# A change to a kernel

A Trainium2 kernel in raw Bass. Each change is traced through the code before it is run; then its result is given, and at the end why.

## The inputs

From the reference program:

~~~python
kernel_name = 'mk_seq_preln_d2_jaxref_r8_13ab1d'
~~~

The reference program's inputs, by name, type and shape:

~~~text
L0_attn_q: float32 [4, 256, 512]
L0_attn_w_qkv: float32 [6144, 512]
L0_attn_w_dense: float32 [512, 4096]
L0_ffn_A: float32 [64, 16, 512]
L0_ffn_B: float32 [64, 512, 16]
L0_ffn_Wr: float32 [64, 512]
L1_attn_Wq: float32 [4096, 512]
L1_attn_Wk: float32 [1024, 512]
L1_attn_Wv: float32 [1024, 512]
L1_attn_Wo: float32 [512, 4096]
L1_attn_q_norm_w: float32 [128]
L1_attn_k_norm_w: float32 [128]
L1_ffn_gate_q: int32 [1792, 512]
L1_ffn_gate_absmax: float32 [14336]
L1_ffn_up_q: int32 [1792, 512]
L1_ffn_up_absmax: float32 [14336]
L1_ffn_down_q: int32 [512, 1792]
L1_ffn_down_absmax: float32 [14336]
~~~

## The kernel

This version passes the check below. Parts that the changes do not touch are left out, as marked.

~~~python
import numpy as np
import concourse.bass as bass
from concourse import mybir
from contextlib import ExitStack
F32 = mybir.dt.float32
F32R = mybir.dt.float32r
I32 = mybir.dt.int32
ALU = mybir.AluOpType
ACT = mybir.ActivationFunctionType
AX = mybir.AxisListType
P = 128
BATCH, SEQ, D = 4, 256, 512
TOK = BATCH * SEQ
NT = TOK // P
DC = D // P
HALF = 512
GROUPS, HEADS = 8, 4
HD = 128
EXPERTS, RANK, TOPK = 64, 16, 16
ER = EXPERTS * RANK
# ... lines 21 to 36 left out
def nf4_lines():
# ... lines 38 to 49 left out
    for sign, first in ((1, 8), (1, 10), (1, 12), (1, 14), (-1, 0), (-1, 2), (-1, 4), (-1, 6)):
        ends = [(q - 7, np.float32(sign) * NF4[q]) for q in (first, first + 1)]
        found = None
        for scale in near(ends[1][1] - ends[0][1], 60):
            for bias in near(float(ends[0][1]) - ends[0][0] * float(scale), 60):
                if all(fused(q, scale, bias) == v for q, v in ends):
                    both = all(in_two(q, scale, bias) == v for q, v in ends)
# ... lines 57 to 120 left out
def norm_begin(batches, who):
    s = [("norm_stats", batches), ("norm_root", batches, who)]
    return s + ([("norm_write", batches[0], "dve")] if who == "dve" else [])
# ... lines 124 to 164 left out
        before = self.last[bank]
# ... lines 166 to 180 left out
def build(nc, x_in, w_attn, w_dense, lora_a, lora_wr, lora_b, norm_w, codes, absmax, kept, out):
    with ExitStack() as ctx:
        def sem(name):
            return ctx.enter_context(nc.semaphore(name))
        def sb(name, shape, dt=F32, scope=ctx):
            return scope.enter_context(nc.sbuf_tensor(name, shape, dt))
# ... lines 187 to 195 left out
        xt_hi = sb("xt_hi", [P, DC, TOK], F32R)
        xt_lo = sb("xt_lo", [P, DC, TOK], F32R)
        ident = sb("ident", [P, P])
        xn = sb("xn", [P, 2, D])
        scores1 = psum("scores1", [P, HEADS, SEQ])
        scores0 = psum("scores0", [P, HEADS, P])
        turned = psum("turned", [P, 3, HEADS, P])
# ... lines 203 to 230 left out
        s_pool = sem("s_pool")
# ... lines 232 to 236 left out
        def mm3(o, l_hi, l_lo, r_hi, r_lo, start=True, stop=True):
            nc.tensor.matmul(o, l_lo, r_hi, start=start, stop=False)
            nc.tensor.matmul(o, l_hi, r_lo, start=False, stop=False)
            return nc.tensor.matmul(o, l_hi, r_hi, start=False, stop=stop)
        def as_f32(ap):
            return ap.bitcast(F32)
# ... lines 243 to 249 left out
        def dve_link(ins):
            ins.then_inc(s_dve, 1)
            dve_chain.up()
            nc.vector.wait_ge(s_dve, dve_chain.value())
        def pool_link(ins):
            ins.then_inc(s_pool, 1)
            pool_chain.up()
            nc.gpsimd.wait_ge(s_pool, pool_chain.value())
# ... lines 258 to 290 left out
        def dve_ring_free(ins):
            ins.then_inc(s_ring_free, 1)
        s_var = sem("s_var")
# ... lines 294 to 318 left out
        def dve_norm_write(b):
            for t in (2 * b, 2 * b + 1):
                nc.vector.tensor_scalar(xn_of(t), x[:, t, :], mv[:, t, 0:1], rstd[:, t:t + 1],
                                  ALU.subtract, ALU.mult).then_inc(s_xn if xn_last[0] is None else s_xn_last, 1)
        def dve_norm(dve, step):
# ... lines 324 to 326 left out
            elif step[0] == "norm_root" and step[2] in ("dve", "all"):
                dve.wait_ge(s_var, dve_vars.value())
                norm_root(nc.vector, dve_link, step[1])
                if step[2] == "all":
                    tiles = slice(2 * step[1][0], 2 * step[1][-1] + 2)
                    nc.vector.scalar_tensor_tensor(shift[:, tiles], mv[:, tiles, 0], -1.0, rstd[:, tiles], ALU.mult,
                                                   ALU.mult).then_inc(s_shift, 1)
            elif step[0] == "norm_write" and step[2] == "dve":
                dve_norm_write(step[1])
            elif step[0] in ("norm_turn", "norm_tile"):
                dve_norm_turn(dve, step)
        def pool_norm(pool, step):
            if step[0] == "norm_stats":
                pool_vars.up()
            elif step[0] == "norm_root" and step[2] == "pool":
# ... lines 342 to 345 left out
                nc.gpsimd.tensor_scalar(shift[:, tiles], shift[:, tiles], -1.0, 0.0, ALU.mult,
                                        ALU.add).then_inc(s_shift, 1)
            elif step[0] in ("norm_turn", "norm_tile"):
# ... lines 349 to 372 left out
            elif step[0] in ("norm_turn", "norm_tile"):
# ... lines 374 to 395 left out
        ones = sb("ones", [P, 32])
# ... lines 397 to 418 left out
        def pool_centre(pool, count, par, code):
            pool.wait_ge(s_codes[par], 48 * count)
            hold(nc.gpsimd)
            nc.gpsimd.tensor_scalar(code[:, par, :], code[:, par, :].bitcast(I32), -7.0, 1.0, ALU.add,
                                    ALU.mult).then_inc(s_centred, 1)
# ... lines 424 to 436 left out
        def pool_value(pool, j, par, lv, deq, am):
# ... lines 438 to 440 left out
            nc.gpsimd.tensor_tensor(deq[:, par, :], deq[:, par, :], am[:, par, :], ALU.mult).then_inc(s_deq, 1)
        RING_TURN = [2 * WT + 2 + 2 * BATCH, 2 * WT + 2 * BATCH + 2 + 2 + 2]
        def split_steps(pool, dst_hi, dst_lo, src, sem_done):
            hold(nc.gpsimd)
            pool_link(nc.gpsimd.tensor_scalar(dst_hi, src, 1.0, 0.0, ALU.mult, ALU.add))
            nc.gpsimd.tensor_tensor(dst_lo, src, as_f32(dst_hi), ALU.subtract).then_inc(sem_done, 1)
        ROWS = HEADS + 1
        behind_first, behind_second = {}, {}
        def attention(layer, scope):
# ... lines 450 to 510 left out
            def act_lead(act, step):
# ... lines 512 to 516 left out
                elif step[0] == "lead_turn":
                    for t in step[1]:
                        act.wait_ge(s_lead_turn, t + 1)
                        nc.scalar.copy(xt_hi[:, :, t * P:(t + 1) * P],
                                       lead_bank(t).rearrange("p (c q) -> p c q", c=DC)).then_inc(s_lead_hi, 1)
            def dve_lead(dve, step):
                if step[0] == "lead_write" and step[1] == "dve":
                    for t in step[2]:
                        nc.vector.tensor_scalar(lv[:, t, :], x[:, t, :], mv[:, t, 0:1], rstd[:, t:t + 1],
                                                ALU.subtract, ALU.mult).then_inc(s_lead_dve, 1)
                elif step[0] == "lead_turn":
                    for t in step[1]:
                        at = slice(t * P, (t + 1) * P)
                        dve.wait_ge(s_lead_hi, t + 1)
                        nc.vector.tensor_tensor(xt_lo[:, :, at], lead_bank(t).rearrange("p (c q) -> p c q", c=DC),
                                                as_f32(xt_hi[:, :, at]), ALU.subtract).then_inc(s_lead_lo, 1)
            def pe_weights(pe, X, g, ahead, b):
                if rms and b is None:
                    pe.wait_ge(s_w, WT * (GROUPS + 1))
                else:
                    pe.wait_ge(s_w, WT * (GROUPS * layer + g + ahead) + REFILL[layer].index(X) + 1)
            def pe_steps(pe, steps, g, b):
                n = None if b is None else S0 + 4 * g + b
                pe_ring.last = [pe_ring.n] * 3
                for step in steps:
# ... lines 542 to 545 left out
                    elif step[0] == "tile":
                        _, X, half, ahead = step
# ... lines 548 to 554 left out
                        cols = slice(half * HALF, (half + 1) * HALF)
# ... lines 556 to 572 left out
                    elif step[0] in ("norm_turn", "norm_tile"):
# ... lines 574 to 656 left out
            def act_steps(act, steps, g, b):
                n = None if b is None else S0 + 4 * g + b
                for step in steps:
# ... lines 660 to 665 left out
                    elif step[0] == "pt_split":
                        for j in range(3):
                            act.wait_ge(s_turned, 3 * (n - 1) + j + 1)
                            nc.scalar.copy(pt_hi[:, j, :, :], turned[:, j, :, :]).then_inc(s_pt_hi, 1)
# ... lines 670 to 680 left out
                    elif step[0] == "pv":
                        for k in range(2):
                            act.wait_ge(s_pv, 2 * (n - 1) + k + 1)
                            nc.scalar.copy(ot_hi[:, k, :, :], turned[:, k, :, :]).then_inc(s_ot_hi, 1)
                    elif step[0] == "tile":
                        _, X, half, ahead = step
                        tile = act_ring_tile(act)
                        tile_b = tile.rearrange("p (b s) -> p b s", b=2)
                        cols = slice(half * HALF, (half + 1) * HALF)
                        if X == V:
                            continue
                        if rms:
                            nc.scalar.activation(sq[:, X - Q0, :], tile, ACT.Square).then_inc(s_sq, 1)
# ... lines 694 to 713 left out
                    elif step[0] == "k_norm":
                        half = step[1]
                        cols = slice(half * HALF, (half + 1) * HALF)
# ... lines 717 to 728 left out
            def dve_steps(dve, steps, g, b):
                n = None if b is None else S0 + 4 * g + b
                for step in steps:
# ... lines 732 to 737 left out
                    elif step[0] == "pt_split":
                        for j in range(3):
                            dve.wait_ge(s_pt_hi, 3 * (n - 1) + j + 1)
                            nc.vector.tensor_tensor(pt_lo[:, j, :, :], turned[:, j, :, :],
                                                    as_f32(pt_hi[:, j, :, :]), ALU.subtract).then_inc(s_pt_lo, 1)
# ... lines 743 to 762 left out
                    elif step[0] == "max":
# ... lines 764 to 766 left out
                        if rms:
                            ins = nc.vector.tensor_tensor(bias[:, k, :], negmax[:, k, :],
                                                          root[:, of // 2, 2 * (of % 2) + k, 0:HEADS], ALU.mult)
                        else:
                            ins = nc.vector.tensor_scalar(bias[:, k, :], negmax[:, k, :], SCALE, None, ALU.mult)
                        ins.then_inc(s_max, 1)
                    elif step[0] == "normalise":
                        k = step[1]
                        pr, width = ((p0, P), (p1, SEQ))[k]
                        dve.wait_ge(s_exp, 2 * n + k + 1)
                        dve_link(nc.vector.reciprocal(rsum[:, k, :], sums[:, k, :]))
                        nc.vector.tensor_tensor(pr[:, :, :], pr[:, :, :],
                                                rsum[:, k, :].unsqueeze(2).to_broadcast([P, HEADS, width]),
                                                ALU.mult).then_inc(s_prob, 1)
                    elif step[0] == "pv":
                        for k in range(2):
                            dve.wait_ge(s_ot_hi, 2 * (n - 1) + k + 1)
                            nc.vector.tensor_tensor(ot_lo[:, k, :, :], turned[:, k, :, :],
                                                    as_f32(ot_hi[:, k, :, :]), ALU.subtract).then_inc(s_ot_lo, 1)
                    elif step[0] == "out":
                        tile = dve_ring_tile(dve)
                        t = 2 * ((b - 1) % 4) + step[1]
                        dve_ring_free(nc.vector.tensor_tensor(x[:, t, :], x[:, t, :], tile, ALU.add))
                    elif step[0] == "tile":
                        _, X, half, ahead = step
                        cols = slice(half * HALF, (half + 1) * HALF)
                        if X == V:
                            tile = dve_ring_tile(dve)
                            dve_ring_free(nc.vector.tensor_copy(vt[:, :], tile))
                        else:
                            tile = dve_ring_tile(dve, after_hi=True)
                            hi, lo = (kt_hi[:, cols], kt_lo[:, cols]) if X == K else \
                                (qt_hi[:, X - Q0, cols], qt_lo[:, X - Q0, cols])
                            dve_ring_free(nc.vector.tensor_tensor(lo, tile, as_f32(hi), ALU.subtract))
                    elif step[0] == "v_turn":
                        tile = dve_ring_tile(dve, after_hi=True, side=True)
                        at = slice(4 * step[1], 4 * step[1] + 4)
                        dve_ring_free(nc.vector.tensor_tensor(
                            v_lo[:, at, :], tile.rearrange("p (t d) -> p t d", d=HD), as_f32(v_hi[:, at, :]),
                            ALU.subtract))
                    elif step[0] == "kv":
                        _, j, half, ahead = step
                        tile = dve_ring_tile(dve, after_hi=True).rearrange("p (t x d) -> p t x d", t=2, x=2)
                        at = slice(2 * j, 2 * j + 2)
                        nc.vector.tensor_scalar(ms[:, at, HEADS], k_sum[:, at], 1.0 / HD, RMS_EPS, ALU.mult, ALU.add)
                        nc.vector.tensor_copy(k_tok[:, at, :], tile[:, :, 0, :])
                        at = slice(4 * half + 2 * j, 4 * half + 2 * j + 2)
                        dve_ring_free(nc.vector.tensor_tensor(v_lo[:, at, :], tile[:, :, 1, :],
                                                              as_f32(v_hi[:, at, :]), ALU.subtract))
                    elif step[0] == "q_rms":
                        tile = dve_ring_tile(dve, side=True)
                        dve_ring_free(nc.vector.tensor_copy(sumsq[:, step[1], :], tile))
                    elif step[0] == "q_rms_turn":
                        tile, half = dve_ring_tile(dve, side=True), step[1]
                        dve_ring_free(nc.vector.tensor_scalar(
                            ms[:, :, 0:HEADS], tile.rearrange("p (t h r) -> p t h r", h=HEADS, r=32)[:, :, :, 0],
                            1.0 / HD, RMS_EPS, ALU.mult, ALU.add))
                        dve_ms[0] = dve_ring.n
                    elif step[0] == "roots":
                        half = step[1]
                        dve.wait_ge(s_ring_free, dve_ring.turns + dve_ms[0])
                        roots(nc.vector, dve_link, root[:, half, :, :], ms[:, :, :], ms_tmp[:, :, :])
                        nc.vector.tensor_tensor(k_tok[:, :, :], k_tok[:, :, :],
                                                root[:, half, :, HEADS:ROWS].to_broadcast([P, HALF // P, HD]),
                                                ALU.mult).then_inc(s_k_scaled, 1)
                        dve_link(nc.vector.reciprocal(ms[:, :, :], root[:, half, :, :]))
# ... lines 833 to 836 left out
                        nc.vector.tensor_tensor(q_slope[:, half, :, :], ms[:, :, 0:HEADS],
                                                of_group.unsqueeze(1).to_broadcast([P, HALF // P, HEADS]),
                                                ALU.mult).then_inc(s_roots, 1)
                        dve.wait_ge(s_roots, dve_roots.value())
                    elif step[0] == "k_norm":
                        cols = slice(step[1] * HALF, (step[1] + 1) * HALF)
                        tile = dve_ring_tile(dve, after_hi=True, side=True)
                        dve_ring_free(nc.vector.scalar_tensor_tensor(kt_lo[:, cols], tile, norm_cols[:, 2:3],
                                                                     as_f32(kt_hi[:, cols]), ALU.mult, ALU.subtract))
# ... lines 846 to 848 left out
            def held(b, X):
                return rms and (b is None or lead2[0] or b == 3 and X in (Q0, Q1, Q2))
            pool_roots = Tally()
            def pool_steps(pool, steps, g, b, refill=True, final=False):
                if b is None and rms:
                    pool_roots.up()
                for step in steps:
# ... lines 856 to 863 left out
                    if step[0] == "tile":
                        _, X, half, ahead = step
                        if half == 1 and refill and not held(b, X):
                            pool.wait_ge(s_ring_full, pool_ring.value())
                            pool_split_w(pool, X, REFILL[layer].index(X))
                    elif step[0] == "kv" and step[1:3] == (1, 1) and refill and not held(b, K):
                        pool.wait_ge(s_ring_full, pool_ring.value())
                        for X in (K, V):
                            pool_split_w(pool, X, REFILL[layer].index(X))
# ... lines 873 to 896 left out
            def sp_steps(sp, steps, g, b, refill=True, final=False):
                for step in steps:
                    if step[0] == "tile" and step[2] == 1 and refill and not held(b, step[1]):
                        sp_load_w(sp, step[1], GROUPS * layer + g + step[3] + 1, REFILL[layer].index(step[1]))
                    elif step[0] == "kv" and step[1:3] == (1, 1) and refill and not held(b, K):
                        for X in (K, V):
                            sp_load_w(sp, X, GROUPS * layer + g + step[3] + 1, REFILL[layer].index(X))
# ... lines 904 to 945 left out
            def pool(eng):
                if layer == 0:
                    nc.gpsimd.memset(deq[:, :, :], 0.0).then_inc(s_kept, 32)
                    eng.wait_ge(s_lead_dve, 3)
                    for X in range(WT):
                        pool_split_w(eng, X, X)
# ... lines 952 to 956 left out
            def sp(eng):
                if layer == 0:
                    for X in range(WT):
                        sp_load_w(eng, X, 0, X)
# ... lines 961 to 964 left out
        def pool_split_w(pool, X, at):
# ... lines 966 to 968 left out
            split_steps(pool, w_hi[:, X, :, :], w_lo[:, X, :, :],
                        w_raw[:, at % 3, :].rearrange("p (c d) -> p c d", c=DC), s_w)
# ... lines 971 to 976 left out
        def sp_load_w(sp, X, group, at):
# ... lines 978 to 981 left out
            sp.dma_start(w_raw[:, at % 3, :], w_attn[group, X, :, :]).then_inc(s_w_raw[at % 3], 16)
        def sp_load_wd(sp, group):
            for h in range(HEADS):
                if not (isinstance(sp_wd.turns, int) and sp_wd.n < 2):
                    sp.wait_ge(s_wd, sp_wd.value() - 1)
                sp_wd.up()
                sp.dma_start(wd_raw[:, h % 2, :], w_dense[group, h, :, :]).then_inc(s_wd_raw[h % 2], 16)
# ... lines 989 to 994 stand in the diff
        s_gate_exp = sem("s_gate_exp")
        s_gates = sem("s_gates")
        s_gates_turned = sem("s_gates_turned")
        s_gates_hi = sem("s_gates_hi")
        s_gates_lo = sem("s_gates_lo")
        s_ranks = sem("s_ranks")
        s_ranks_out = sem("s_ranks_out")
        s_spread_gates = sem("s_spread_gates")
        s_gated = sem("s_gated")
        s_gated_hi = sem("s_gated_hi")
        s_gated_lo = sem("s_gated_lo")
# ... lines 1006 to 1046 stand in the diff
            gated = [tuple(w[:, :, :].rearrange("p h d -> p (h d)").rearrange("p (c q) -> p c q", q=SEQ)
                           for w in (wd_hi, wd_lo))]
            gated.append(tuple(sb(f"gated_{name}", [P, EC, SEQ], F32R, scope) for name in ("hi", "lo")))
            rank_banks = [scores1[:, 0:2, :], scores1[:, 2:4, :]]
            gate_banks = [turned[:, k, :, :].rearrange("p a b -> p (a b)").rearrange("p (c q) -> p c q", q=SEQ)
                          for k in (1, 2)]
            def piece(step):
                p = step[1]
# ... lines 1055 to 1062 stand in the diff
                eng.dma_start(a_raw[:, :, 0:EXPERTS], lora_wr).then_inc(s_lora_raw[0], 16)
                eng.dma_start(a_raw[:, :, EXPERTS:AW], lora_a).then_inc(s_lora_raw[0], 16)
                eng.wait_ge(s_split, UNITS + 1)
                eng.dma_start(b_raw, lora_b).then_inc(s_lora_raw[1], 16)
            scores_at, out_at = [0], [0]
            def pe_steps(eng, steps):
                for step in steps:
                    b = step[1] if len(step) > 1 else None
                    if step[0] == "scores":
                        tokens = slice(b * SEQ, (b + 1) * SEQ)
                        tile = pe_ring_bank(eng)
                        if b == 0:
# ... lines 1075 to 1091 stand in the diff
                        n = UNITS * b + u
                        tokens = slice(b * SEQ, (b + 1) * SEQ)
                        if n < UNITS:
                            eng.wait_ge(s_split, u + 2)
# ... lines 1096 to 1102 stand in the diff
                                          stop=c == DC - 1)
                        ins.then_inc(s_ranks, 1)
                    elif step[0] == "turn_gates":
                        eng.wait_ge(s_gates, b + 1)
# ... lines 1107 to 1113 stand in the diff
                        n = UNITS * b + u
                        if n == 0:
                            eng.wait_ge(s_spread, 1)
                        eng.wait_ge(s_gates_lo, b + 1)
                        if n >= 2:
# ... lines 1119 to 1128 stand in the diff
                            eng.wait_ge(s_split, 2 * UNITS + 1)
                        eng.wait_ge(s_gated_lo, UNITS * (b + 1))
                        for t in range(2):
                            tile = pe_ring_bank(eng)
                            at = slice(t * P, (t + 1) * P)
                            for c in range(EC):
                                ins = mm3(tile, gated[b % 2][0][:, c, at], gated[b % 2][1][:, c, at], b_hi[:, c, :],
                                          b_lo[:, c, :], start=c == 0, stop=c == EC - 1)
                            pe_ring_done(ins)
                    elif step[0] == "norm_turn":
                        pe_norm_turn(eng, step)
            def act_steps(eng, steps):
                for step in steps:
                    b = step[1] if len(step) > 1 else None
                    if step[0] in ("split_a", "split_b"):
                        raw, hi, _, landed, count = piece(step)
                        if count == 1:
                            eng.wait_ge(s_scores, GROUPS * BATCH)
                        eng.wait_ge(landed, 32 if landed is s_lora_raw[0] else 16)
                        nc.scalar.copy(hi, raw).then_inc(s_split_hi, 1)
                    elif step[0] == "scores":
                        act_ring.take()
                    elif step[0] == "router":
                        eng.wait_ge(s_top, b + 1)
# ... lines 1153 to 1159 stand in the diff
                        n = UNITS * b + step[2]
                        eng.wait_ge(s_ranks, n + 1)
                        if n == UNITS // 2:
                            eng.wait_ge(s_spread, 1)
                        if b:
                            eng.wait_ge(s_gated_lo, n - UNITS + 1)
                        nc.scalar.copy(ranks[:, 2 * step[2]:2 * step[2] + 2, :],
                                       rank_banks[step[2] % 2]).then_inc(s_ranks_out, 1)
                    elif step[0] == "turn_gates":
# ... lines 1169 to 1176 stand in the diff
                        if b and step[2] == 0:
                            eng.wait_ge(s_ring_full, out_at[0])
                        if b == 1 and step[2] == 0:
                            eng.wait_ge(s_split, 2 * UNITS + 1)
                        at = slice(2 * step[2], 2 * step[2] + 2)
                        nc.scalar.copy(gated[b % 2][0][:, at, :], ranks[:, at, :]).then_inc(s_gated_hi, 1)
                    elif step[0] == "out":
                        act_ring.take()
                        act_ring.take()
                        out_at[0] = act_ring.n
                    elif step[0] in NORM_STEPS:
                        act_norm(eng, step)
            def pool_steps(eng, steps):
# ... lines 1190 to 1202 stand in the diff
                        hi, lo = gated[step[1] % 2]
                        nc.gpsimd.tensor_tensor(lo[:, at, :], ranks[:, at, :], as_f32(hi[:, at, :]),
                                                ALU.subtract).then_inc(s_gated_lo, 1)
                    elif step[0] == "scores":
                        pool_ring.up()
                    elif step[0] == "out":
# ... lines 1209 to 1213 left out
            def dve_steps(eng, steps):
                for step in steps:
                    b = step[1] if len(step) > 1 else None
                    if step[0] in ("split_a", "split_b"):
                        raw, hi, lo, _, count = piece(step)
                        eng.wait_ge(s_split_hi, count)
# ... lines 1220 to 1233 stand in the diff
                        eng.wait_ge(s_ranks_out, n + 1)
                        eng.wait_ge(s_spread_gates, n + 1)
                        at = slice(2 * step[2], 2 * step[2] + 2)
                        nc.vector.tensor_tensor(ranks[:, at, :], ranks[:, at, :], gate_banks[step[2] % 2],
                                                ALU.mult).then_inc(s_gated, 1)
                    elif step[0] == "out":
                        for t in (2 * b, 2 * b + 1):
                            tile = dve_ring_tile(eng)
                            dve_ring_free(nc.vector.tensor_tensor(x[:, t, :], x[:, t, :], tile, ALU.add))
                    elif step[0] in NORM_STEPS:
                        dve_norm(eng, step)
            def router(eng, b):
                eng.wait_ge(s_turned_scores, b + 1)
                dve_link(nc.vector.tensor_copy(score[:, :, :], turned[:, 0, 0:2, 0:EXPERTS]))
                for t in range(2):
                    ins = nc.vector.max(top[:, t, 0, :], score[:, t, :])
                dve_link(ins)
                nc.vector.tensor_scalar(top_neg[:, :], top[:, :, 0, 0], -1.0, None, ALU.mult).then_inc(s_top, 1)
                for k in range(2):
                    for t in range(2):
                        ins = nc.vector.match_replace(rest[:, t, k, :], top[:, t, k, :],
                                                      rest[:, t, 0, :] if k else score[:, t, :], TAKEN)
                    dve_link(ins)
                    if k == 0:
                        for t in range(2):
                            ins = nc.vector.max(top[:, t, 1, :], rest[:, t, 0, :])
# ... lines 1260 to 1271 stand in the diff
            def pe(eng):
                pe_steps(eng, expert_steps())
            def act(eng):
                act_steps(eng, expert_steps())
            def dve(eng):
                dve_steps(eng, expert_steps())
# ... lines 1278 to 1297 left out
        def ffn_hi(act, k, i=0):
# ... lines 1299 to 1302 left out
            nc.scalar.copy(wq_hi[:, k, :], ffn_source(k)).then_inc(s_wq_hi, 1)
        def ffn_lo(pool, k, i=0):
            pool.wait_ge(s_wq_hi, TILES * i + k + 1)
            hold(nc.gpsimd)
            nc.gpsimd.tensor_tensor(wq_lo[:, k, :], ffn_source(k), as_f32(wq_hi[:, k, :]),
                                    ALU.subtract).then_inc(s_wq, 1)
        def nf4(scope):
# ... lines 1310 to 1318 left out
            gu = [tuple(turned[:, k, :, :].rearrange("p a b -> p (a b)") for k in range(2)),
                  tuple(scores1[:, k:k + 2, :].rearrange("p a b -> p (a b)") for k in (0, 2))]
            dn = [ring[:, 0, :], ring[:, 1, :], scores0[:, :, :].rearrange("p a b -> p (a b)"),
                  turned[:, 2, :, :].rearrange("p a b -> p (a b)")]
# ... lines 1323 to 1331 left out
            def downs(more):
# ... lines 1333 to 1335 left out
                return s + [("add", 0)] + (tops(0, 1) if more else []) + [("down", 1), ("add", 1)]
            def rest(more):
# ... lines 1338 to 1340 left out
            opening += [("norm_write", 3, "dve"), ("norm_turn", 2), ("silu", 0), ("h", 0), ("h_hi", 0), ("norm_turn", 3)]
# ... lines 1342 to 1344 left out
            middle = [("centre", 1, 0)] + splits(0, 4) + [("unit", 0)] + second_tile(0) + rest(True)
            closing = [("centre", 1, 0)] + splits(0, 4) + [("unit", 0)] + second_tile(0) + rest(False)
# ... lines 1347 to 1396 left out
            def act_steps(eng, steps, i):
                for step in steps:
# ... lines 1399 to 1404 left out
                    elif step[0] == "h_hi":
# ... lines 1406 to 1408 left out
                        nc.scalar.copy(h_hi[:, mm, half * HALF:(half + 1) * HALF],
                                       hf[:, step[1] % 2, :]).then_inc(s_h_hi, 1)
                    elif step[0] == "lines":
                        _, par, half, ahead = step
                        if isinstance(i, int) and i == 0 and (par, half, ahead) == (0, 0, 0):
                            eng.wait_ge(s_scores, 2 * GROUPS * BATCH)
# ... lines 1415 to 1438 left out
            def dve_steps(eng, steps, i):
                for step in steps:
                    if step[0] in NORM_STEPS:
                        dve_norm(eng, step)
                    elif step[0] == "h":
# ... lines 1444 to 1446 left out
                        nc.vector.tensor_tensor(hf[:, step[1] % 2, :], sg[:, step[1] % 2, :],
                                                gu[step[1] % 2][1], ALU.mult).then_inc(s_h, 1)
                    elif step[0] == "h_lo":
                        u = 4 * i + step[1]
                        mm, half = step[1] % 2, step[1] // 2
                        cols = slice(half * HALF, (half + 1) * HALF)
                        eng.wait_ge(s_h_hi, u + 1)
                        nc.vector.tensor_tensor(h_lo[:, mm, cols], hf[:, step[1] % 2, :],
                                                as_f32(h_hi[:, mm, cols]), ALU.subtract).then_inc(s_h_lo, 1)
# ... lines 1456 to 1458 left out
                    elif step[0] == "add":
                        for t in range(4 * step[1], 4 * step[1] + 4):
                            eng.wait_ge(s_dn, NT * i + t + 1)
                            nc.vector.tensor_tensor(x[:, t, :], x[:, t, :], dn[t % 4], ALU.add).then_inc(s_added, 1)
            def dve(eng):
                walk(eng, dve_steps, [(dve_chain, 4)])
            def pe_steps(eng, steps, i):
                for step in steps:
                    if step[0] == "unit":
                        k = step[1]
                        u, mm, half = 4 * i + k, k % 2, k // 2
                        cols = slice(half * HALF, (half + 1) * HALF)
# ... lines 1471 to 1473 left out
                        for kind in range(2):
# ... lines 1475 to 1477 left out
                            for c in range(DC):
                                at = slice(c * P, (c + 1) * P)
                                ins = mm3(gu[k % 2][kind], wq_hi[:, w, at], wq_lo[:, w, at], xt_hi[:, c, cols],
                                          xt_lo[:, c, cols], start=c == 0, stop=c == DC - 1)
                            ins.then_inc(s_gu, 1)
                    elif step[0] == "down":
# ... lines 1484 to 1486 left out
                        for t in range(4 * step[1], 4 * step[1] + 4):
                            above(eng, s_added, NT * i + t - 3)
                            for mm in range(2):
                                at = slice(t * P, (t + 1) * P)
                                ins = mm3(dn[t % 4], h_hi[:, mm, at], h_lo[:, mm, at], wq_hi[:, 4 + mm, :],
# ... lines 1492 to 1544 left out
        def _(pool):
# ... lines 1546 to 1552 left out
            nc.gpsimd.memset(ones[:, :], 1.0).then_inc(s_const, 1)
# ... lines 1554 to 1624 left out
~~~

## The check

Each version is built for the chip and then run in the instruction-level simulator with its race detector on. The run must end, and the outputs must be finite and agree with the reference within bounds. A version can fail by a data race, a semaphore race, a deadlock, NaN or inf, wrong values, a read of memory that it has not written, or a refusal by the build. The simulator fills memory that was never written with NaN and refuses most reads of bytes that still belong to an earlier tile.

## Change 1, to the kernel above

~~~diff
--- before.py
+++ after.py
@@ -989,6 +989,7 @@
         s_lora_raw = [sem(f"s_lora_raw{i}") for i in range(2)]
         s_split_hi = sem("s_split_hi")
         s_split = sem("s_split")
+        s_fold = sem("s_fold")
         s_spread = sem("s_spread")
         s_turned_scores = sem("s_turned_scores")
         s_top = sem("s_top")
@@ -1006,41 +1007,41 @@
         AW = EXPERTS + ER
         UNITS = ER // 256
         def expert_steps():
-            ranks = lambda b: [("ranks", b, u) for u in range(UNITS)]
-            def gated(b):
-                units = [("gated", b, u) for u in range(UNITS)]
-                if b == BATCH - 1:
-                    return units
-                return [("turn_gates", b), ("scores", b + 1)] + units[0:1] + [("turn_scores", b + 1)] + units[1:]
-            s = ranks(0)[2:3] + [("norm_turn", 2)] + norm_begin([3], "pool") + ranks(0)[3:4] + gated(0)
-            s += [("norm_write", 3, "act"), ("router", 1)]
-            for p in range(UNITS):
-                s += [("split_b", p)] + ranks(1)[p:p + 1] + ([("norm_turn", 3)] if p == 1 else [])
-            s += [("out", 0)]
-            s += gated(1) + [("router", 2)] + norm_begin([0], "pool") + ranks(2)
-            s += [("norm_write", 0, "act"), ("out", 1), ("norm_turn", 0)] + gated(2)
-            s += [("router", 3)] + norm_begin([1], "pool") + ranks(3)[0:3] + [("turn_gates", 3)] + ranks(3)[3:4]
-            s += gated(3) + [("norm_write", 1, "act"), ("out", 2), ("norm_turn", 1)] + norm_begin([2], "pool")
+            rank = lambda b, u: ("ranks", b, u)
+            gated = lambda b, u: ("gated", b, u)
+            split = lambda p: ("split_b", p)
+            s = [rank(0, 2), ("norm_turn", 2)] + norm_begin([3], "pool") + [rank(0, 3)]
+            s += [("turn_gates", 0), ("scores", 1), gated(0, 0), ("turn_scores", 1), gated(0, 1), ("router", 1)]
+            s += [split(0), rank(1, 0), gated(0, 2), split(1), rank(1, 1), gated(0, 3), ("norm_write", 3, "act")]
+            s += [split(2), rank(1, 2), ("norm_turn", 3), split(3), rank(1, 3), ("out", 0)]
+            s += [("turn_gates", 1), ("scores", 2), gated(1, 0), ("turn_scores", 2), gated(1, 1), ("router", 2)]
+            s += [rank(2, 0), gated(1, 2), rank(2, 1), gated(1, 3)] + norm_begin([0], "pool") + [rank(2, 2), rank(2, 3)]
+            s += [("norm_write", 0, "act"), ("out", 1), ("norm_turn", 0)]
+            s += [("turn_gates", 2), ("scores", 3), gated(2, 0), ("turn_scores", 3), gated(2, 1), ("router", 3)]
+            s += [rank(3, 0), gated(2, 2), rank(3, 1), gated(2, 3)] + norm_begin([1], "pool") + [rank(3, 2)]
+            s += [("turn_gates", 3), gated(3, 0), gated(3, 1), rank(3, 3), gated(3, 2), gated(3, 3)]
+            s += [("norm_write", 1, "act"), ("out", 2), ("norm_turn", 1)] + norm_begin([2], "pool")
             s += [("norm_write", 2, "act"), ("out", 3), ("norm_turn", 2)]
             return s
         def experts(scope):
-            a_hi = sb("a_hi", [P, DC, AW], F32R, scope)
-            a_lo = sb("a_lo", [P, DC, AW], F32R, scope)
+            a_hi = sb("a_hi", [P, DC, ER], F32R, scope)
+            a_lo = sb("a_lo", [P, DC, ER], F32R, scope)
+            wr = sb("wr", [P, DC, 2, EXPERTS], F32R, scope)
             ranks = sb("ranks", [P, EC, SEQ], F32, scope)
-            spread = sb("spread", [EXPERTS, ER], F32R, scope)
-            gates_hi = sb("gates_hi", [EXPERTS, SEQ], F32R, scope)
-            gates_lo = sb("gates_lo", [EXPERTS, SEQ], F32R, scope)
-            scores_t = sb("scores_t", [EXPERTS, SEQ], F32, scope)
+            spread = sb("spread", [P, ER], F32R, scope)
+            gates = sb("gates", [P, SEQ], F32R, scope)
+            fold = sb("fold", [P, 4, EXPERTS], F32, scope)
+            scores_t = sb("scores_t", [P, SEQ], F32, scope)
             score = sb("score", [P, 2, EXPERTS], F32, scope)
             rest = sb("rest", [P, 2, 2, EXPERTS], F32, scope)
-            gate = sb("gate", [P, 2, EXPERTS], F32, scope)
+            gate = sb("gate", [P, 2, 2, EXPERTS], F32, scope)
             top = sb("top", [P, 2, 2, 8], F32, scope)
             top_neg = sb("top_neg", [P, 2], F32, scope)
             gsum = sb("gsum", [P, 2], F32, scope)
             grec = sb("grec", [P, 80], F32, scope)
             b_hi = sb("b_hi", [P, EC, D], F32R, scope)
             b_lo = sb("b_lo", [P, EC, D], F32R, scope)
-            sb("behind_attention", [P, 640], F32, scope)
+            sb("behind_attention", [P, 512], F32, scope)
             with ExitStack() as raw:
                 a_raw = sb("a_raw", [P, DC, AW], F32, raw)
             b_raw = a_raw[:, :, :].rearrange("p c e -> p (c e)")[:, 0:EC * D].rearrange("p (c d) -> p c d", d=D)
@@ -1055,8 +1056,10 @@
                 if step[0] == "split_b":
                     at = slice(2 * p, 2 * p + 2)
                     return b_raw[:, at, :], b_hi[:, at, :], b_lo[:, at, :], s_lora_raw[1], UNITS + 1 + p + 1
-                at = slice(EXPERTS + 256 * (p - 1), EXPERTS + 256 * p) if p else slice(0, EXPERTS)
-                return a_raw[:, :, at], a_hi[:, :, at], a_lo[:, :, at], s_lora_raw[0], p + 1
+                if p == 0:
+                    return a_raw[:, :, 0:EXPERTS], wr[:, :, 0, :], wr[:, :, 1, :], s_lora_raw[0], 1
+                at = slice(256 * (p - 1), 256 * p)
+                return a_raw[:, :, EXPERTS:AW][:, :, at], a_hi[:, :, at], a_lo[:, :, at], s_lora_raw[0], p + 1
             def sp(eng):
                 eng.wait_ge(s_ring_full, last_slots[0])
                 eng.wait_ge(s_kept, 16 * EARLY + 32)
@@ -1075,17 +1078,20 @@
                             eng.wait_ge(s_split, 1)
                         eng.wait_ge(s_ring_free, xt_at[b])
                         for c in range(DC):
-                            ins = mm3(tile[0:EXPERTS, 0:SEQ], a_hi[:, c, 0:EXPERTS], a_lo[:, c, 0:EXPERTS],
-                                      xt_hi[:, c, tokens], xt_lo[:, c, tokens], start=c == 0, stop=c == DC - 1)
+                            both = wr[:, c, :, :].rearrange("p a e -> p (a e)")
+                            nc.tensor.matmul(tile[:, 0:SEQ], both, xt_lo[:, c, tokens], start=c == 0, stop=False)
+                            ins = nc.tensor.matmul(tile[:, 0:SEQ], both, xt_hi[:, c, tokens], start=False,
+                                                   stop=c == DC - 1)
                         pe_ring_done(ins)
                         scores_at[0] = pe_ring.n
                     elif step[0] == "turn_scores":
                         eng.wait_ge(s_ring_free, scores_at[0])
+                        eng.wait_ge(s_fold, 1)
                         if b:
                             eng.wait_ge(s_top, b)
                         for t in range(2):
-                            ins = nc.tensor.transpose(turned[:, 0, t, 0:EXPERTS], scores_t[:, t * P:(t + 1) * P],
-                                                      ident[0:EXPERTS, 0:EXPERTS])
+                            ins = nc.tensor.matmul(turned[:, 0, t, 0:EXPERTS], scores_t[:, t * P:(t + 1) * P],
+                                                   fold[:, 0, :], start=True, stop=True)
                         ins.then_inc(s_turned_scores, 1)
                     elif step[0] == "ranks":
                         u = step[2]
@@ -1096,7 +1102,7 @@
                         if n >= 2:
                             eng.wait_ge(s_ranks_out, n - 1)
                         for k in range(2):
-                            at = EXPERTS + (2 * u + k) * P
+                            at = (2 * u + k) * P
                             for c in range(DC):
                                 ins = mm3(rank_banks[u % 2][:, k, :], a_hi[:, c, at:at + P], a_lo[:, c, at:at + P],
                                           xt_hi[:, c, tokens], xt_lo[:, c, tokens], start=c == 0,
@@ -1107,7 +1113,8 @@
                         if b:
                             eng.wait_ge(s_gates_lo, b)
                         for t in range(2):
-                            ins = nc.tensor.transpose(scores0[0:EXPERTS, t, :], gate[:, t, :], ident[:, :])
+                            ins = nc.tensor.transpose(scores0[:, t, :],
+                                                      gate[:, t, :, :].rearrange("p k e -> p (k e)"), ident[:, :])
                         ins.then_inc(s_gates_turned, 1)
                     elif step[0] == "gated":
                         u = step[2]
@@ -1119,10 +1126,8 @@
                             eng.wait_ge(s_gated, n - 1)
                         for k in range(2):
                             cols = slice((2 * u + k) * P, (2 * u + k + 1) * P)
-                            nc.tensor.matmul(gate_banks[u % 2][:, k, :], spread[:, cols], gates_lo[:, :],
-                                             start=True, stop=False)
-                            ins = nc.tensor.matmul(gate_banks[u % 2][:, k, :], spread[:, cols], gates_hi[:, :],
-                                                   start=False, stop=True)
+                            ins = nc.tensor.matmul(gate_banks[u % 2][:, k, :], spread[:, cols], gates[:, :],
+                                                   start=True, stop=True)
                         ins.then_inc(s_spread_gates, 1)
                     elif step[0] == "out":
                         if b == 0:
@@ -1153,7 +1158,7 @@
                         if b:
                             eng.wait_ge(s_gates_turned, b)
                         for t in range(2):
-                            ins = nc.scalar.activation(gate[:, t, :], score[:, t, :], ACT.Exp,
+                            ins = nc.scalar.activation(gate[:, t, 0, :], score[:, t, :], ACT.Exp,
                                                        bias=top_neg[:, t:t + 1])
                         ins.then_inc(s_gate_exp, 1)
                     elif step[0] == "ranks":
@@ -1169,8 +1174,8 @@
                         eng.wait_ge(s_gates_turned, b + 1)
                         if b:
                             eng.wait_ge(s_spread_gates, UNITS * b)
-                        nc.scalar.copy(gates_hi[:, :].rearrange("p (t q) -> p t q", q=P),
-                                       scores0[0:EXPERTS, 0:2, :]).then_inc(s_gates_hi, 1)
+                        nc.scalar.copy(gates[:, :].rearrange("p (t q) -> p t q", q=P),
+                                       scores0[:, 0:2, :]).then_inc(s_gates_hi, 1)
                     elif step[0] == "gated":
                         n = UNITS * b + step[2]
                         eng.wait_ge(s_gated, n + 1)
@@ -1190,13 +1195,18 @@
                 for step in steps:
                     if step[0] == "spread":
                         eng.wait_ge(s_scores, GROUPS * BATCH)
+                        nc.gpsimd.tensor_tensor(fold[:, 0, :], ident[:, 0:EXPERTS], ident[:, EXPERTS:P],
+                                                ALU.add).then_inc(s_fold, 1)
                         ones = ranks[0:EXPERTS, EC // 2:EC, :].rearrange("p c d -> p (c d)")
                         pool_link(nc.gpsimd.memset(ones, 1.0))
                         pool_link(nc.gpsimd.affine_select(out=ones, in_=ones, compare_op=ALU.is_ge, fill=0.0, base=0,
                                                           pattern=[[1, ER]], channel_multiplier=-RANK))
                         pool_link(nc.gpsimd.affine_select(out=ones, in_=ones, compare_op=ALU.is_ge, fill=0.0,
                                                           base=RANK - 1, pattern=[[-1, ER]], channel_multiplier=RANK))
-                        nc.gpsimd.tensor_scalar(spread[:, :], ones, 1.0, 0.0, ALU.mult, ALU.add).then_inc(s_spread, 1)
+                        pool_link(nc.gpsimd.tensor_scalar(spread[0:EXPERTS, :], ones, 1.0, 0.0, ALU.mult, ALU.add))
+                        nc.gpsimd.tensor_scalar(spread[EXPERTS:P, :], ones, 1.0, 0.0, ALU.mult,
+                                                ALU.add).then_inc(s_spread, 1)
+                        eng.wait_ge(s_spread, 1)
                     elif step[0] == "gated":
                         eng.wait_ge(s_gated_hi, UNITS * step[1] + step[2] + 1)
                         at = slice(2 * step[2], 2 * step[2] + 2)
@@ -1220,14 +1230,13 @@
                         nc.vector.tensor_tensor(lo, raw, as_f32(hi), ALU.subtract).then_inc(s_split, 1)
                     elif step[0] == "scores":
                         tile = dve_ring_tile(eng)
-                        dve_ring_free(nc.vector.tensor_copy(scores_t[:, :], tile[0:EXPERTS, 0:SEQ]))
+                        dve_ring_free(nc.vector.tensor_copy(scores_t[:, :], tile[:, 0:SEQ]))
                     elif step[0] == "router":
                         router(eng, b)
                     elif step[0] == "turn_gates":
                         eng.wait_ge(s_gates_hi, b + 1)
-                        nc.vector.tensor_tensor(gates_lo[:, :].rearrange("p (t q) -> p t q", q=P),
-                                                scores0[0:EXPERTS, 0:2, :],
-                                                as_f32(gates_hi[:, :]).rearrange("p (t q) -> p t q", q=P),
+                        second = gates[EXPERTS:P, :].rearrange("p (t q) -> p t q", q=P)
+                        nc.vector.tensor_tensor(second, scores0[EXPERTS:P, 0:2, :], as_f32(second),
                                                 ALU.subtract).then_inc(s_gates_lo, 1)
                     elif step[0] == "gated":
                         n = UNITS * b + step[2]
@@ -1260,12 +1269,12 @@
                         dve_link(ins)
                 dve_link(nc.vector.tensor_scalar(rest[:, :, 0, :], rest[:, :, 1, :], TAKEN, None, ALU.is_equal))
                 eng.wait_ge(s_gate_exp, b + 1)
-                dve_link(nc.vector.tensor_tensor(gate[:, :, :], gate[:, :, :], rest[:, :, 0, :], ALU.mult))
-                dve_link(nc.vector.tensor_reduce(gsum[:, :], gate[:, :, :], AX.X, ALU.add))
+                dve_link(nc.vector.tensor_tensor(rest[:, :, 1, :], gate[:, :, 0, :], rest[:, :, 0, :], ALU.mult))
+                dve_link(nc.vector.tensor_reduce(gsum[:, :], rest[:, :, 1, :], AX.X, ALU.add))
                 dve_link(nc.vector.reciprocal(grec[:, 0:2], gsum[:, :]))
                 dve_link(nc.vector.tensor_scalar(grec[:, 0:2], grec[:, 0:2], LORA_SCALE, None, ALU.mult))
-                nc.vector.tensor_tensor(gate[:, :, :], gate[:, :, :],
-                                        grec[:, 0:2].unsqueeze(2).to_broadcast([P, 2, EXPERTS]),
+                nc.vector.tensor_tensor(gate[:, :, :, :], rest[:, :, 1:2, :].to_broadcast([P, 2, 2, EXPERTS]),
+                                        grec[:, 0:2].unsqueeze(2).unsqueeze(3).to_broadcast([P, 2, 2, EXPERTS]),
                                         ALU.mult).then_inc(s_gates, 1)
             behind_first["pe"], behind_first["act"] = pe_steps, act_steps
             behind_first["dve"], behind_first["pool"] = dve_steps, pool_steps
~~~

### Trace

1. Hunks in order.
 - `s_fold` added.
 - `expert_steps` reordered: ranks, gated and split_b interleave.
 - Buffers: `a_hi`/`a_lo` shrink to ER columns, `wr` is new, `spread` and `scores_t` reach 128 partitions, `gates` replaces two buffers, `fold` is new, `gate` doubles, and the pad goes from 640 to 512 floats.
 - `piece`: p == 0 goes to `wr`, and the other pieces shift by EXPERTS.
 - PE scores: two matmuls over 128 output rows. PE turn_scores: a matmul with `fold` after waiting on `s_fold`.
 - PE ranks index, PE turn_gates (128 rows) and PE gated (one matmul).
 - ACT exp destination and gates copy.
 - Pool: makes `fold` and the second half of `spread`.
 - DVE: scores copy, residual on partitions 64..127, router tail.

2. Layout in bytes per partition. Old: a_hi and a_lo 2*17408 = 34816. New: 2*16384 + wr 2048 = 34816, so `ranks` does not move. `spread` is 4096 and `gates` 1024. `fold` 4*64*4 = 1024 takes exactly the old gates_lo place, so scores_t, score and rest stay. `gate` grows by 512, moving top, top_neg, gsum, grec, b_hi and b_lo up 512. The pad shrinks by 512, so `a_raw` stays. Does the early load into a_raw meet attention data anew? No, its address is unchanged.

3. Scores. `both` is [128, 128]: columns 0..63 are wr hi, 64..127 wr lo. c=0 starts with xt_lo, then xt_hi; c=3 stops. Row e holds hi*(lo+hi) and row 64+e holds lo*(lo+hi). The group has one start in its ring bank, 256 fp32 wide, 1024 bytes. `wr` halves are written by split_a 0 (ACT hi, DVE lo, s_split 1), and PE waits `s_split, 1`. DVE copies all 128 rows before `dve_ring_free`.

4. turn_scores. fold[p, e] = ident[p, e] + ident[p, 64+e] is 1 where p mod 64 = e, so scores_t.T @ fold adds both rows and gives [128 tokens, 64]. Only `fold[:, 0, :]` is ever read, and that is what Pool writes. Two starts hit bank turned[:, 0]; the second clears bits only, and neither output accumulates later, so data remains. Reuse is guarded by `s_top, b`, since the router's copy is linked before s_top.

5. Can scores_t be overwritten while PE reads it? DVE scores(2) comes after router(1), whose first wait is s_turned_scores >= 2; scores(3) likewise follows router(2). That ordering holds in the new list. scores(1) follows router(0), which sits in unprinted tail steps.

6. Is `fold` written too early? Pool writes it after `s_scores >= 32`, in the same step that fills spread and half of ranks, while gates_lo at that address was first written at turn_gates. Which attention buffer lay at bytes 48128..48383 of the scope is left out. Nothing printed puts a live buffer there; this stays the open risk. The PE wait on s_fold needs Pool to reach "spread"; Pool's wait there is on attention scores, which PE issued earlier. The spread step's place in the tail is left out too.

7. Spread on Pool. `ones` is linked after memset and both affine_selects. The first half is now linked, and the second half carries s_spread. PE gated n=0 and ACT ranks n=2 both wait for 1, which now follows both copies. Input at partition 0 with output at 64, 64 partitions: both starts are multiples of 32, in SBUF. The Trainium skill does not give a rule against it for GpSimd.

8. Gates. Transposing gate[:, t, (k e)] puts both copies on 128 rows of scores0, 2*128 columns in one bank. ACT rounds all rows into `gates`; DVE waits s_gates_hi b+1 and replaces rows 64..127 by scores0 minus the rounded value, an aligned in-place elementwise operation, one PSUM input and one SBUF input. PE gated waits s_gates_lo b+1. One matmul then sums hi + lo, K = 128, with spread rows repeated. ACT's overwrite waits `s_spread_gates, UNITS*b`: 4, 8, 12. For b=3, gated(2,3) is already ahead in every list, so 12 is reachable.

9. Router tail. rest[:, :, 1, :] is read by the linked is_equal before being overwritten by gate*mask; the reduce and final multiply read it after links. The final output is [P,2,2,64]; three free dims fit the tensor_tensor layout. gate[:, t, 1, :] may still be read by the previous transpose? DVE waits s_gate_exp b+1, and ACT waited s_gates_turned b first; closed. Every element of gate is written before the transpose.

10. Reordered ranks. n=4, rank(1,0): ACT needs s_gated_lo 1, gated(0,0) ahead. n=5 needs 2, gated(0,1) ahead. n=6 and 7 need 3 and 4; gated(0,2) and (0,3) are ahead. Middle, n=9: needs 6, gated(1,1) ahead. Last, n=15: needs 12, long done. DVE gated(0,2) waits s_ranks_out 3 while it may read 5; n=2's copy is included, and rank(1,2) cannot overwrite that slot before s_gated_lo 3. gated(3,0) before rank(3,3) needs only ranks_out 13.

11. Bank reuse. PE rank n waits s_ranks_out n-1; for n=15 that is 14, n=13's copy. Gated n waits s_gated n-1. Both are independent of interleaving, as each kind keeps its own order.

12. Router(1) stands before split(0). DVE needs s_turned_scores 2, which PE issues before gated(0,1); ACT router(1) needs s_top 2 and s_gates_turned 1. No cycle. split_b 0 needs the b_raw load, which waits only on s_split 5. PE out(0) needs s_gated_lo 4, met by Pool gated(0,3).

13. Gated buffers. gated(1,0) comes after all four splits, s_split 9 reachable; gated(2,0) follows out(1), gated(3,0) waits for out(1), the last reader of gated[1]. norm_write 3 follows norm_turn 2; norm_turn 3 precedes scores(3). norm_turn 0 and 1 follow the last ranks of batches 0 and 1. xt is safe.

14. Arithmetic: scores gain a lo*lo term and the gates sum is the same pair, so values stay close. Forecast: a pass; the riskiest new access is the early Pool write of `fold`, covered by `eng.wait_ge(s_scores, GROUPS * BATCH)` and for its reader by `eng.wait_ge(s_fold, 1)`. If wrong, a data race against an unprinted attention buffer is the likeliest failure.

Verdict before the run: it passes the check (chance of passing: 73 in 100).

### Result

The version passed the check. It also gave the right result on a Trainium2 chip.

## Why change 1 passed

A near version failed with a data race:

~~~text
RaceCondition: Serialization hazard (Pool instruction with Q7 core 0 writing SBUF partitions 64-79 then Pool instruction with Q7 core 4 writing SBUF partitions 64-79): the earlier instruction is Pool instruction #304 and engine Pool is only synchronized with Pool instructions through #303 when the current instruction issues; two Q7 cores both reading, or both writing, the same 16 SBUF partitions at the same time can corrupt data and hang the Pool engine (seen on trn2 hardware). Make the Pool engine wait for the earlier instruction's completion before it issues the current one.
Earlier instruction:
[cut]
~~~

From that version to this one:

~~~diff
--- before.py
+++ after.py
@@ -1207,4 +1207,5 @@
                         nc.gpsimd.tensor_scalar(spread[EXPERTS:P, :], ones, 1.0, 0.0, ALU.mult,
                                                 ALU.add).then_inc(s_spread, 1)
+                        eng.wait_ge(s_spread, 1)
                     elif step[0] == "gated":
                         eng.wait_ge(s_gated_hi, UNITS * step[1] + step[2] + 1)
~~~

The most fragile place is the new Pool write `nc.gpsimd.tensor_scalar(spread[EXPERTS:P, :], ones, ...)`. Its output starts at partition 64, so core 0 writes partitions 64-79. An instruction whose output starts at partition 0 and spans 128 partitions gives those same partitions to core 4.

The message states the deciding rule: two Q7 cores both writing, or both reading, the same 16 partitions at once can corrupt data and hang the Pool engine. Pool must therefore wait for the earlier completion before it issues the later one. The Trainium skill's GPSIMD page adds that consecutive Pool instructions are no barrier between cores, since each core moves on when its own share is done.

The near version differs only by lacking `eng.wait_ge(s_spread, 1)` after that write. There the write still raised `s_spread`, and PE and ACT waited on it, but Pool did not. The message has Pool synchronized only through #303, with #304 as the earlier instruction. #304 is the second-half write: its output starts at partition 64, so core 0 writes partitions 64-79, and the one added line, a wait for that write's increment, removes the fault. The later instruction is cut; it is likely a following Pool write over all 128 partitions. The added wait holds Pool until the write has completed. The first-half copy before it is closed by `pool_link`. This version also gave the right result on a chip; the near version's run on a chip is not shown.

The trace in hindsight. The forecast was right, but its reasons miss the real risk. Step 7 examined the second-half write and said "The Trainium skill does not give a rule against it". It never considered the next Pool instruction or `eng.wait_ge(s_spread, 1)`.

Step 14 is false in "the riskiest new access is the early Pool write of `fold`": the near run fails at partitions 64-79, on the `spread` write.

Step 12 is false in "waits only on s_split 5": on the same SP queue, `eng.wait_ge(s_ring_full, last_slots[0])` and `eng.wait_ge(s_kept, 16 * EARLY + 32)` stand ahead of that load.

Steps 5 and 6 rested on left-out lines: the place of router(0), the place of the spread step, and the attention buffer under `fold`. The pass reports no race there.

To carry over. When a change adds a Pool instruction whose operand starts at a partition other than 0, count the cores from that start and check that Pool itself waits for its completion before a Pool instruction with another start touches the same partitions. A semaphore awaited only by other engines does not close this by itself.
